# Reordering of the per-batch schedule on the Pool, Scalar and Vector engines, with the weight loads split over two DMA queues

A Trainium2 kernel in raw Bass, reviewed for correctness before it was run.

## The reference

~~~python
import numpy as np
import jax
import jax.numpy as jnp
def _softmax(x, axis=-1):
    return jax.nn.softmax(x, axis=axis)
def _gelu(x):
    return jax.nn.gelu(x, approximate=True)
def _silu(x):
    return jax.nn.silu(x)
def _sigmoid(x):
    return jax.nn.sigmoid(x)
def _layernorm(x, axis=-1, eps=1e-05):
    m = jnp.mean(x, axis=axis, keepdims=True)
    v = jnp.var(x, axis=axis, keepdims=True)
    return (x - m) / jnp.sqrt(v + eps)
def _scatter_add(tgt, idx, src, axis=0):
    return tgt.at[idx].add(src)
def _segment_sum(src, seg, n):
    return jax.ops.segment_sum(src, seg, n)
kernel_name = 'mk_xattn_ffn_d1_seqx_r4_925c16'
def setup_inputs(seed: int=0):
    np.random.seed(seed)
    _w = jnp.asarray
    def _rec_inputs():
        import jax
        import jax.numpy as jnp
        _rk = jax.random.key(seed)
        x = -0.0003929 + 0.9999 * jax.random.normal(jax.random.fold_in(_rk, 1), (32, 128, 1024), jnp.float32)
        _lenS = 128 - jax.random.randint(jax.random.fold_in(_rk, 7), (32,), 0, max(1, 128 // 4) + 1, jnp.int32)
        _lenS2 = 128 - jax.random.randint(jax.random.fold_in(_rk, 8), (32,), 0, max(1, 128 // 4) + 1, jnp.int32)
        _ctx_1024P = jax.random.normal(jax.random.fold_in(_rk, 11), (32, 16, 256), jnp.float32)
        _ctx_1024c = jax.random.dirichlet(jax.random.fold_in(_rk, 511), 0.3 * jnp.ones((16,), jnp.float32), (32, 128))
        _ctx_1024t = jnp.einsum('bsk,bkd->bsd', _ctx_1024c, _ctx_1024P)
        _ctx_1024t = _ctx_1024t * jax.lax.rsqrt(jnp.mean(jnp.square(_ctx_1024t)) + 1e-12) * 0.953939
        ctx_1024 = -1.39393e-06 + 0.999914 * (_ctx_1024t + 0.3 * jax.random.normal(jax.random.fold_in(_rk, 611), (32, 128, 256), jnp.float32))
        return (x, ctx_1024)
    x, ctx_1024 = _rec_inputs()
    def _L0_xattn_setup():
        import jax, jax.numpy as jnp
        import numpy as np
        import math
        DIM_V = 128
        key = jax.random.key(seed)
        k1, k2, k3, k4, k5, k6 = jax.random.split(key, 6)
        B, C, N, M = (8, DIM_V, 1024, 256)
        pcd_up = jax.random.normal(k1, (B, C, N), dtype=jnp.float32)
        pcd_down = jax.random.normal(k2, (B, C, M), dtype=jnp.float32)
        s = 1.0 / math.sqrt(C)
        Wq = jax.random.normal(k3, (C, C), dtype=jnp.float32) * s
        Wk = jax.random.normal(k4, (C, C), dtype=jnp.float32) * s
        Wv = jax.random.normal(k5, (C, C), dtype=jnp.float32) * s
        Wskip = jax.random.normal(k6, (C, C), dtype=jnp.float32) * s
        return {'pcd_up': pcd_up, 'pcd_down': pcd_down, 'Wq': Wq, 'Wk': Wk, 'Wv': Wv, 'Wskip': Wskip}
    _L0_xattn_all = _L0_xattn_setup()
    _L0_xattn_in = {k: v for k, v in _L0_xattn_all.items() if k in ('Wq', 'Wk', 'Wv', 'Wskip')}
    del _L0_xattn_all
    def _L0_ffn_setup():
        import jax, jax.numpy as jnp
        import numpy as np
        B, S, IN, OUT = (4, 512, 1024, 1024)
        def _dequant_weight(qweight, scales, zeros):
            low = qweight & 15
            high = qweight >> 4 & 15
            w_int = jnp.stack([low, high], axis=1).reshape(-1, qweight.shape[1])
            zp = jnp.round(zeros / scales)
            return (w_int.astype(jnp.float32) - zp.T) * scales.T
        key = jax.random.key(seed)
        k_x, k_q, k_s, k_z, k_b = jax.random.split(key, 5)
        x = jax.random.normal(k_x, (B, S, IN), dtype=jnp.float32)
        qweight = jax.random.randint(k_q, (IN // 2, OUT), 0, 64, dtype=jnp.int32)
        scales = jax.random.uniform(k_s, (OUT, 1), minval=0.01, maxval=0.05, dtype=jnp.float32)
        zeros = jax.random.normal(k_z, (OUT, 1), dtype=jnp.float32) * 0.1
        bias = jax.random.normal(k_b, (OUT,), dtype=jnp.float32) * 0.02
        return {'x': x, 'qweight': qweight, 'scales': scales, 'zeros': zeros, 'bias': bias}
    _L0_ffn_all = _L0_ffn_setup()
    _L0_ffn_in = {k: v for k, v in _L0_ffn_all.items() if k in ('qweight', 'scales', 'zeros', 'bias')}
    del _L0_ffn_all
    return {'x': x, 'ctx_1024': ctx_1024, 'L0_xattn_Wq': _L0_xattn_in['Wq'], 'L0_xattn_Wk': _L0_xattn_in['Wk'], 'L0_xattn_Wv': _L0_xattn_in['Wv'], 'L0_xattn_Wskip': _L0_xattn_in['Wskip'], 'L0_ffn_qweight': _L0_ffn_in['qweight'], 'L0_ffn_scales': _L0_ffn_in['scales'], 'L0_ffn_zeros': _L0_ffn_in['zeros'], 'L0_ffn_bias': _L0_ffn_in['bias']}
def reference(x, ctx_1024, L0_xattn_Wq, L0_xattn_Wk, L0_xattn_Wv, L0_xattn_Wskip, L0_ffn_qweight, L0_ffn_scales, L0_ffn_zeros, L0_ffn_bias):
    import jax
    import jax.numpy as jnp
    def _L0_xattn_ref(pcd_up, pcd_down, Wq, Wk, Wv, Wskip):
        import jax, jax.numpy as jnp
        import numpy as np
        import math
        DIM_V = 128
        q = jnp.einsum('oc,bcn->bon', Wq, pcd_up)
        k = jnp.einsum('oc,bcm->bom', Wk, pcd_down)
        v = jnp.einsum('oc,bcm->bom', Wv, pcd_down)
        C = q.shape[1]
        scale = jnp.sqrt(jnp.asarray(C, dtype=q.dtype))
        energy = jnp.einsum('bcn,bcm->bnm', q, k) / scale
        attention = jax.nn.softmax(energy, axis=-1)
        x = jnp.einsum('bnm,bcm->bcn', attention, v)
        skip = jnp.einsum('oc,bcn->bon', Wskip, pcd_up)
        return skip + x
    def _L0_ffn_ref(x, qweight, scales, zeros, bias):
        import jax, jax.numpy as jnp
        import numpy as np
        B, S, IN, OUT = (4, 512, 1024, 1024)
        def _dequant_weight(qweight, scales, zeros):
            low = qweight & 15
            high = qweight >> 4 & 15
            w_int = jnp.stack([low, high], axis=1).reshape(-1, qweight.shape[1])
            zp = jnp.round(zeros / scales)
            return (w_int.astype(jnp.float32) - zp.T) * scales.T
        w = _dequant_weight(qweight, scales, zeros)
        y = jnp.einsum('bsi,io->bso', x.astype(jnp.float32), w) + bias
        return y.astype(x.dtype)
    x = x + _L0_xattn_ref(_layernorm(x, axis=-1), ctx_1024, L0_xattn_Wq, L0_xattn_Wk, L0_xattn_Wv, L0_xattn_Wskip)
    x = x + _L0_ffn_ref(_layernorm(x, axis=-1), L0_ffn_qweight, L0_ffn_scales, L0_ffn_zeros, L0_ffn_bias)
    return x
_drawn_inputs = setup_inputs
def setup_inputs(seed=0):
    import zlib
    import numpy as np
    out = dict(_drawn_inputs(seed))
    spreads = {}
    factors = {'L0_ffn_zeros': 8.0, 'L0_ffn_bias': 8.0}
    for name, (base, spread) in spreads.items():
        noise = np.random.default_rng([zlib.crc32(name.encode()), seed]).standard_normal(out[name].shape)
        drawn = base * np.exp(spread * noise) if base else spread * noise
        out[name] = jnp.asarray(drawn.astype(out[name].dtype))
    for name, factor in factors.items():
        out[name] = (out[name] * factor).astype(out[name].dtype)
    return out
~~~

## The kernel before

This version passed the check below.

~~~python
import numpy as np
import concourse.bass as bass
from concourse import mybir
from contextlib import ExitStack
F32 = mybir.dt.float32
F32R = mybir.dt.float32r
F16 = mybir.dt.float16
I32 = mybir.dt.int32
ALU = mybir.AluOpType
ACT = mybir.ActivationFunctionType
AX = mybir.AxisListType
def xattn_ffn_program(nc, x, ctx_in, wq, wk, wv, wskip, qweight, scales, zeros, bias, out):
    B, C, N = x.shape
    M = ctx_in.shape[2]
    OUT = qweight.shape[1]
    P = nc.NUM_PARTITIONS
    HALF = 512
    HALVES = N // HALF
    NT = N // P
    MT = M // P
    CHUNKS = 4
    TPC = NT // CHUNKS
    KT = N // P
    QT = qweight.shape[0] // P
    ZT = OUT // P
    EPS = 1e-5
    XN_SCALE = 1024.0
    SM_SCALE = 1.0 / float(np.sqrt(np.float32(C)))
    ROUND = float(2 ** 23)
    es = ExitStack()
    with es:
        def sb(name, shape, dt=F32):
            return es.enter_context(nc.sbuf_tensor("sb_" + name, shape, dt))
        def pb(name, shape, dt=F32):
            return es.enter_context(nc.psum_tensor("ps_" + name, shape, dt))
        def sem(name):
            return es.enter_context(nc.semaphore("s_" + name))
        def sems(name, n):
            return [sem(f"{name}{k}") for k in range(n)]
        wq_sb, wk_sb, wv_sb, wskip_sb = (sb(n, [C, C]) for n in ("wq", "wk", "wv", "wskip"))
        KEY, VAL, SKIP = range(3)
        proj_hi = sb("proj_hi", [C, 3, C], F32R)
        proj_lo = sb("proj_lo", [C, 3, C], F32R)
        ident = sb("ident", [P, P])
        neg_half = sb("neg_half", [P, 1])
        q_sb = sb("q", [P, QT, OUT], I32)
        nib_sb = sb("nib", [P, 2, 2, OUT], I32)
        wf = sb("wf", [P, KT, OUT], F16)
        scale_row = sb("scale_row", [P, OUT])
        zps_row = sb("zps_row", [P, OUT])
        bias_row = sb("bias_row", [P, OUT])
        ones = sb("ones", [P, P])
        zp_sb = sb("zp", [P, 10, ZT])
        zp_small = sb("zp_small", [P, ZT], mybir.dt.uint32)
        zp_diag = sb("zp_diag", [P, ZT, P])
        x_sb = sb("x", [P, 2, N])
        ctx_sb = sb("ctx", [P, 2, M])
        ctx_hi, ctx_lo = (sb(n, [P, M], F32R) for n in ("ctx_hi", "ctx_lo"))
        xl = sb("xl", [P, N])
        xl_hi, xl_lo = (sb(n, [P, 2, N], F32R) for n in ("xl_hi", "xl_lo"))
        kv_hi, kv_lo = (sb(n, [P, 2, 2 * M], F32R) for n in ("kv_hi", "kv_lo"))
        prob = sb("prob", [P, CHUNKS, TPC, M])
        neg_max = sb("neg_max", [P, CHUNKS, TPC])
        esum = sb("esum", [P, CHUNKS, TPC])
        rsum = sb("rsum", [P, CHUNKS, TPC])
        pt_hi, pt_lo = (sb(n, [P, HALVES, MT, HALF], F32R) for n in ("pt_hi", "pt_lo"))
        x1 = sb("x1", [P, 2, N])
        xn = sb("xn", [P, N])
        xnt_hi, xnt_lo = (sb(n, [P, KT, P], F16) for n in ("xnt_hi", "xnt_lo"))
        rest = sb("rest", [P, 2, OUT])
        prod = sb("prod", [P, HALVES, HALF])
        o_sb = sb("o", [P, 2, OUT])
        st1, st2 = (sb(n, [P, HALVES, 6]) for n in ("st1", "st2"))
        mv1, mv2 = (sb(n, [P, 2]) for n in ("mv1", "mv2"))
        ve1, ve2, rstd1, rstd2 = (sb(n, [P, 1]) for n in ("ve1", "ve2", "rstd1", "rstd2"))
        nb1, nb2, rs2, spare = (sb(n, [P, 1]) for n in ("nb1", "nb2", "rs2", "spare"))
        ps_e = [pb(f"e{k}", [P, TPC, M]) for k in range(2)]
        ps_t = [pb(f"t{k}", [P, HALF]) for k in range(2)]
        ps_o = pb("o", [P, HALF])
        ps_kv = pb("kv", [P, 2 * M])
        ps_y = [pb(f"y{k}", [P, HALF]) for k in range(HALVES)]
        x_loaded, ctx_loaded, stored = sems("x_loaded", 2), sems("ctx_loaded", 2), sems("stored", 2)
        w_loaded, q_loaded, rows_loaded = sem("w_loaded"), sems("q_loaded", QT), sem("rows_loaded")
        ident_made, ident_zero = sem("ident_made"), sem("ident_zero")
        proj_done, proj_hi_done, proj_lo_done = sem("proj_done"), sem("proj_hi_done"), sem("proj_lo_done")
        nib_done, wf_done, zp_step, zs_loaded = sem("nib_done"), sem("wf_done"), sem("zp_step"), sem("zs_loaded")
        diag_done, zprow_done, rows_done = sem("diag_done"), sem("zprow_done"), sem("rows_done")
        mv1_done, st1_done, ve1_done, rstd1_done = (sem(n) for n in ("mv1", "st1", "ve1", "rstd1"))
        xl_done, xlhi_done, xllo_done = (sem(n) for n in ("xl", "xlhi", "xllo"))
        ctxhi_done, ctxlo_done, kv_done = sem("ctxhi"), sem("ctxlo"), sem("kv")
        kvhi_done, kvlo_done = sem("kvhi"), sem("kvlo")
        scores_done, max_done, exp_done = sems("scores", CHUNKS), sems("max", CHUNKS), sems("exp", CHUNKS)
        rsum_done, norm_done = sems("rsum", CHUNKS), sems("norm", CHUNKS)
        pt_done, pthi_done, ptlo_done = sems("pt", CHUNKS), sems("pthi", CHUNKS), sems("ptlo", CHUNKS)
        attn_done, x1_done = sems("attn", HALVES), sems("x1", HALVES)
        st2_done, mv2_done, ve2_done, rstd2_done = (sem(n) for n in ("st2", "mv2", "ve2", "rstd2"))
        nb1_done, nb2_done, xn_done = sem("nb1"), sem("nb2"), sem("xn")
        xnt_done, xnthi_done, xntlo_done = sems("xnt", HALVES), sems("xnthi", HALVES), sems("xntlo", HALVES)
        zpt_done, addx1_done, rest_done = sem("zpt"), sem("addx1"), sem("rest")
        y_done, prod_done, out_done = sems("y", HALVES), sems("prod", HALVES), sems("out", HALVES)
        def ran(b, back=0):
            return not isinstance(b, int) or 0 <= b - back < B
        def arrived(c, par, per=16):
            return (c - par) * (per // 2) + per
        def run_steps(eng, step):
            step(-1, 1)
            step(0, 0)
            step(1, 1)
            with eng.Fori(2, B - 3, 2) as b:
                step(b, 0)
                step(b + 1, 1)
            for b in range(B - 2, B + 2):
                step(b, b % 2)
        block = es.enter_context(nc.Block())
        @block.sync
        def _(sp):
            sp.dma_start(x_sb[:, 0, :], x[0, :, :]).then_inc(x_loaded[0], 16)
            sp.dma_start(ctx_sb[:, 0, :], ctx_in[0, :, :]).then_inc(ctx_loaded[0], 16)
            q_tiles = qweight.rearrange("(t p) o -> p t o", p=P)
            for t in range(QT):
                sp.dma_start(q_sb[:, t, :], q_tiles[:, t, :]).then_inc(q_loaded[t], 16)
                if t == 1:
                    sp.dma_start(x_sb[:, 1, :], x[1, :, :]).then_inc(x_loaded[1], 16)
                    sp.dma_start(ctx_sb[:, 1, :], ctx_in[1, :, :]).then_inc(ctx_loaded[1], 16)
            for row, src in ((scale_row, scales), (bias_row, bias)):
                sp.dma_start(row[:, :], src.broadcast_to((P, OUT))).then_inc(rows_loaded, 16)
            def step(b, par):
                q = b - 2
                if ran(q):
                    sp.wait_ge(out_done[0], q + 1)
                    sp.dma_start(out[q, :, 0:HALF], o_sb[:, par, 0:HALF]).then_inc(stored[par], 16)
                if ran(b) and ran(b + 2):
                    sp.wait_ge(ctxlo_done, b + 1)
                    sp.dma_start(ctx_sb[:, par, :], ctx_in[b + 2, :, :]).then_inc(ctx_loaded[par], 16)
                if ran(q):
                    sp.wait_ge(out_done[1], q + 1)
                    sp.dma_start(out[q, :, HALF:OUT], o_sb[:, par, HALF:OUT]).then_inc(stored[par], 16)
                if ran(b) and ran(b + 2):
                    sp.wait_ge(x1_done[1], b + 1)
                    sp.dma_start(x_sb[:, par, :], x[b + 2, :, :]).then_inc(x_loaded[par], 16)
            run_steps(sp, step)
            for par in range(2):
                sp.wait_ge(stored[par], 32 * (B // 2))
        @block.gpsimd
        def _(pool):
            pool.memset(ident[:, :], 0.0).then_inc(ident_zero, 1)
            pool.memset(ones[:, :], 1.0).then_inc(ident_made, 1)
            pool.memset(neg_half[:, :], -0.5).then_inc(ident_zero, 1)
            pool.wait_ge(ident_zero, 2)
            pool.affine_select(out=ident[:, :], in_=ident[:, :], compare_op=ALU.not_equal, fill=1.0,
                               base=0, pattern=[[-1, P]], channel_multiplier=1).then_inc(ident_made, 1)
            pool.wait_ge(ident_made, 2)
            def write_out(q, par, h):
                pool.wait_ge(prod_done[h], q + 1)
                if h == 0:
                    pool.wait_ge(rest_done, q + 1)
                    if ran(q, 2):
                        pool.wait_ge(stored[par], arrived(q - 2, par, 32))
                cols = slice(h * HALF, (h + 1) * HALF)
                pool.tensor_tensor(o_sb[:, par, cols], prod[:, h, :], rest[:, par, cols],
                                   ALU.add).then_inc(out_done[h], 1)
            def step(b, par):
                n, p, q = b + 1, b - 1, b - 2
                if ran(q):
                    write_out(q, par, 0)
                if ran(p):
                    r = rest[:, 1 - par, :]
                    pool.wait_ge(zpt_done, p + 1)
                    pool.tensor_tensor(r, r, x1[:, 1 - par, :], ALU.add).then_inc(addx1_done, 1)
                if ran(n):
                    pool.wait_ge(ve1_done, n + 1)
                    pool.tensor_tensor(rstd1[:, :], ve1[:, :], neg_half[:, :], ALU.pow).then_inc(rstd1_done, 1)
                    pool.wait_ge(ctxhi_done, n + 1)
                    pool.tensor_tensor(ctx_lo[:, :], ctx_sb[:, 1 - par, :], ctx_hi[:, :].bitcast(F32),
                                       ALU.subtract).then_inc(ctxlo_done, 1)
                if ran(p):
                    pool.wait_ge(addx1_done, p + 1)
                    if isinstance(p, int) and p == 0:
                        pool.wait_ge(rows_loaded, 32)
                    pool.tensor_tensor(r, r, bias_row[:, :], ALU.add).then_inc(rest_done, 1)
                if ran(q):
                    write_out(q, par, 1)
                if ran(n):
                    pool.wait_ge(xlhi_done, n + 1)
                    pool.tensor_tensor(xl_lo[:, 1 - par, :], xl[:, :], xl_hi[:, 1 - par, :].bitcast(F32),
                                       ALU.subtract).then_inc(xllo_done, 1)
                if ran(b):
                    pool.wait_ge(ve2_done, b + 1)
                    pool.tensor_tensor(rstd2[:, :], ve2[:, :], neg_half[:, :], ALU.pow).then_inc(rstd2_done, 1)
            run_steps(pool, step)
        @block.scalar
        def _(act):
            for k, src in enumerate((zeros, scales)):
                act.dma_start(zp_sb[:, k, :], src.rearrange("a (p t) -> (a p) t", t=ZT)).then_inc(zs_loaded, 16)
            for dst, src in ((wk_sb, wk), (wq_sb, wq), (wv_sb, wv), (wskip_sb, wskip)):
                act.dma_start(dst[:, :], src).then_inc(w_loaded, 16)
            for k in (KEY, VAL, SKIP):
                act.wait_ge(proj_done, 3)
                act.activation(proj_hi[:, k, :], ps_t[0][:, k * C:(k + 1) * C], ACT.Copy,
                               scale=SM_SCALE if k == KEY else 1.0).then_inc(proj_hi_done, 1)
            def exps(b, j):
                act.wait_ge(max_done[j], b + 1)
                if ran(b, 1):
                    act.wait_ge(pt_done[j], b)
                for t in range(TPC):
                    done = act.activation(prob[:, j, t, :], ps_e[j % 2][:, t, :], ACT.Exp,
                                          bias=neg_max[:, j, t:t + 1], accum_out=esum[:, j, t:t + 1])
                done.then_inc(exp_done[j], 1)
            def probs_hi(b, j):
                h, cols = j // 2, slice((j % 2) * TPC * P, (j % 2 + 1) * TPC * P)
                act.wait_ge(pt_done[j], b + 1)
                if ran(b, 1):
                    act.wait_ge(attn_done[h], b)
                act.activation(pt_hi[:, h, :, cols], ps_t[j % 2][:, :].rearrange("p (m n) -> p m n", m=MT),
                               ACT.Copy).then_inc(pthi_done[j], 1)
            def xn_hi(p, h):
                act.wait_ge(xnt_done[h], p + 1)
                if h == 0 and ran(p, 1):
                    act.wait_ge(y_done[1], p)
                act.activation(xnt_hi[:, 4 * h:4 * h + 4, :], ps_t[h][:, :].rearrange("p (k r) -> p k r", r=P),
                               ACT.Copy).then_inc(xnthi_done[h], 1)
            def unpack(t):
                act.wait_ge(nib_done, t + 1)
                act.activation(wf[:, 2 * t:2 * t + 2, :], nib_sb[:, t % 2, :, :], ACT.Copy).then_inc(wf_done, 1)
            def step(b, par):
                n, p = b + 1, b - 1
                if ran(p):
                    act.wait_ge(nb2_done, p + 1)
                    if ran(p, 1):
                        act.wait_ge(xnt_done[1], p)
                    act.activation(xn[:, :], x1[:, 1 - par, :], ACT.Identity, bias=nb2[:, :],
                                   scale=rstd2[:, :], accum_out=rs2[:, :]).then_inc(xn_done, 1)
                if ran(b):
                    exps(b, 0)
                if ran(p):
                    act.wait_ge(xn_done, p + 1)
                    if ran(p, 2):
                        act.wait_ge(out_done[1], p - 1)
                    if isinstance(p, int) and p == 0:
                        act.wait_ge(rows_done, 2)
                    act.activation(rest[:, 1 - par, :], zps_row[:, :], ACT.Copy,
                                   scale=rs2[:, :]).then_inc(zpt_done, 1)
                if ran(b):
                    exps(b, 1)
                if ran(n):
                    act.wait_ge(ctx_loaded[1 - par], arrived(n, 1 - par))
                    if ran(n, 1):
                        act.wait_ge(kv_done, n)
                    act.activation(ctx_hi[:, :], ctx_sb[:, 1 - par, :], ACT.Copy).then_inc(ctxhi_done, 1)
                if ran(b):
                    exps(b, 2)
                    probs_hi(b, 0)
                    exps(b, 3)
                    probs_hi(b, 1)
                if ran(b):
                    probs_hi(b, 2)
                if ran(n):
                    act.wait_ge(nb1_done, n + 1)
                    if ran(n, 1):
                        act.wait_ge(xllo_done, n)
                    act.activation(xl[:, :], x_sb[:, 1 - par, :], ACT.Identity, bias=nb1[:, :],
                                   scale=rstd1[:, :]).then_inc(xl_done, 1)
                if ran(b):
                    probs_hi(b, 3)
                if ran(p):
                    xn_hi(p, 0)
                if ran(n):
                    act.wait_ge(xl_done, n + 1)
                    act.activation(xl_hi[:, 1 - par, :], xl[:, :], ACT.Copy).then_inc(xlhi_done, 1)
                if ran(p):
                    xn_hi(p, 1)
                if ran(n):
                    act.wait_ge(kv_done, n + 1)
                    if ran(n, 2):
                        act.wait_ge(attn_done[1], n - 1)
                    act.activation(kv_hi[:, 1 - par, :], ps_kv[:, :], ACT.Copy).then_inc(kvhi_done, 1)
                if isinstance(b, int) and b < 1:
                    unpack(2 * b + 2)
                    unpack(2 * b + 3)
            run_steps(act, step)
        @block.vector
        def _(dve):
            def stats1(n, par, h):
                if h == 0:
                    dve.wait_ge(x_loaded[par], arrived(n, par))
                last = dve.bn_stats(st1[:, h, :], x_sb[:, par, h * HALF:(h + 1) * HALF])
                if h == HALVES - 1:
                    last.then_inc(st1_done, 1)
            def aggregate1(n):
                dve.wait_ge(st1_done, n + 1)
                dve.tensor_copy(spare[:, :], st1[:, 0, 0:1])
                dve.bn_aggr(mv1[:, :], st1[:, :, :]).then_inc(mv1_done, 1)
            def variance1(n):
                dve.wait_ge(mv1_done, n + 1)
                dve.tensor_scalar(ve1[:, :], mv1[:, 1:2], EPS, 1.0, ALU.add, ALU.mult).then_inc(ve1_done, 1)
            def offset1(n):
                dve.wait_ge(rstd1_done, n + 1)
                if ran(n, 1):
                    dve.wait_ge(xl_done, n)
                dve.scalar_tensor_tensor(nb1[:, :], mv1[:, 0:1], -1.0, rstd1[:, :], ALU.mult,
                                         ALU.mult).then_inc(nb1_done, 1)
            def row_max(b, j):
                dve.wait_ge(scores_done[j], b + 1)
                dve.tensor_reduce(neg_max[:, j, :], ps_e[j % 2][:, :, :], AX.X, ALU.max,
                                  negate=True).then_inc(max_done[j], 1)
            def invert(b, j):
                dve.wait_ge(exp_done[j], b + 1)
                dve.reciprocal(rsum[:, j, :], esum[:, j, :]).then_inc(rsum_done[j], 1)
            def normalise(b, j):
                dve.wait_ge(rsum_done[j], b + 1)
                for t in range(TPC):
                    last = dve.tensor_scalar(prob[:, j, t, :], prob[:, j, t, :], rsum[:, j, t:t + 1], None,
                                             ALU.mult)
                last.then_inc(norm_done[j], 1)
            def probs_lo(b, j):
                h, cols = j // 2, slice((j % 2) * TPC * P, (j % 2 + 1) * TPC * P)
                dve.wait_ge(pthi_done[j], b + 1)
                dve.tensor_tensor(pt_lo[:, h, :, cols], ps_t[j % 2][:, :].rearrange("p (m n) -> p m n", m=MT),
                                  pt_hi[:, h, :, cols].bitcast(F32), ALU.subtract).then_inc(ptlo_done[j], 1)
            def scale_product(q, h):
                dve.wait_ge(y_done[h], q + 1)
                if ran(q, 1):
                    dve.wait_ge(out_done[h], q)
                dve.tensor_tensor(prod[:, h, :], ps_y[h][:, :], scale_row[:, h * HALF:(h + 1) * HALF],
                                  ALU.mult).then_inc(prod_done[h], 1)
            def residual(b, par, h):
                cols = slice(h * HALF, (h + 1) * HALF)
                dve.wait_ge(attn_done[h], b + 1)
                if h == 0 and ran(b, 2):
                    dve.wait_ge(addx1_done, b - 1)
                dve.tensor_tensor(x1[:, par, cols], ps_o[:, :], x_sb[:, par, cols],
                                  ALU.add).then_inc(x1_done[h], 1)
            def stats2(b, par, h):
                dve.wait_ge(x1_done[h], b + 1)
                last = dve.bn_stats(st2[:, h, :], x1[:, par, h * HALF:(h + 1) * HALF])
                if h == HALVES - 1:
                    last.then_inc(st2_done, 1)
            def moments2(b):
                dve.wait_ge(st2_done, b + 1)
                dve.tensor_copy(spare[:, :], st2[:, 0, 0:1])
                dve.bn_aggr(mv2[:, :], st2[:, :, :]).then_inc(mv2_done, 1)
                dve.wait_ge(mv2_done, b + 1)
                dve.tensor_scalar(ve2[:, :], mv2[:, 1:2], EPS, XN_SCALE ** -2, ALU.add,
                                  ALU.mult).then_inc(ve2_done, 1)
            def offset2(b):
                dve.wait_ge(rstd2_done, b + 1)
                if ran(b, 1):
                    dve.wait_ge(xn_done, b)
                dve.scalar_tensor_tensor(nb2[:, :], mv2[:, 0:1], -1.0, rstd2[:, :], ALU.mult,
                                         ALU.mult).then_inc(nb2_done, 1)
            def xn_lo(p, h):
                dve.wait_ge(xnthi_done[h], p + 1)
                dve.tensor_tensor(xnt_lo[:, 4 * h:4 * h + 4, :], ps_t[h][:, :].rearrange("p (k r) -> p k r", r=P),
                                  xnt_hi[:, 4 * h:4 * h + 4, :], ALU.subtract).then_inc(xntlo_done[h], 1)
            def nibbles(t):
                dve.wait_ge(q_loaded[t], 16)
                if t >= 2:
                    dve.wait_ge(wf_done, t - 1)
                dve.tensor_scalar(nib_sb[:, t % 2, 0, :], q_sb[:, t, :], 15, None, ALU.bitwise_and)
                dve.tensor_scalar(nib_sb[:, t % 2, 1, :], q_sb[:, t, :], 4, 15, ALU.logical_shift_right,
                                  ALU.bitwise_and).then_inc(nib_done, 1)
            def zero_points():
                count = [0]
                def link(ins):
                    count[0] += 1
                    ins.then_inc(zp_step, 1)
                    dve.wait_ge(zp_step, count[0])
                def cut(hi, lo, v):
                    link(dve.tensor_scalar(hi.bitcast(I32), v.bitcast(I32), -4096, None, ALU.bitwise_and))
                    link(dve.tensor_tensor(lo, v, hi, ALU.subtract))
                z, s, recip, quot, qh, ql, sh, sl, rem, tmp = (zp_sb[:, k, :] for k in range(10))
                dve.wait_ge(zs_loaded, 32)
                link(dve.reciprocal(recip, s))
                link(dve.tensor_tensor(quot, z, recip, ALU.mult))
                cut(qh, ql, quot)
                cut(sh, sl, s)
                for n, (u, v) in enumerate(((qh, sh), (qh, sl), (ql, sh), (ql, sl))):
                    link(dve.tensor_tensor(tmp, u, v, ALU.mult))
                    link(dve.tensor_tensor(rem, z if n == 0 else rem, tmp, ALU.subtract))
                link(dve.tensor_tensor(tmp, rem, recip, ALU.mult))
                link(dve.tensor_tensor(quot, quot, tmp, ALU.add))
                link(dve.scalar_tensor_tensor(qh, quot, -1.0, quot, ALU.mult, ALU.max))
                link(dve.tensor_scalar(zp_small[:, :], qh, ROUND, None, ALU.is_lt))
                link(dve.tensor_scalar(qh, qh, ROUND, ROUND, ALU.add, ALU.subtract))
                link(dve.tensor_scalar(ql, quot, 0.0, 2.0, ALU.is_ge, ALU.mult))
                link(dve.tensor_scalar(ql, ql, 1.0, None, ALU.subtract))
                link(dve.tensor_tensor(qh, qh, ql, ALU.mult))
                link(dve.copy_predicated(quot, zp_small[:, :], qh))
                link(dve.scalar_tensor_tensor(rem, quot, -1.0 / XN_SCALE, s, ALU.mult, ALU.mult))
                dve.wait_ge(ident_made, 2)
                for t in range(ZT):
                    last = dve.tensor_scalar(zp_diag[:, t, :], ident[:, :], rem[:, t:t + 1], None, ALU.mult)
                last.then_inc(diag_done, 1)
            def zero_point_row():
                dve.wait_ge(zprow_done, 1)
                row = zps_row[:, :].rearrange("m (p t) -> m t p", t=ZT)
                for h in range(HALVES):
                    last = dve.tensor_copy(row[:, 4 * h:4 * h + 4, :],
                                           ps_y[h][:, :].rearrange("m (t p) -> m t p", p=P))
                last.then_inc(rows_done, 1)
                dve.wait_ge(rows_loaded, 32)
                dve.tensor_scalar(scale_row[:, :], scale_row[:, :], 1.0 / XN_SCALE, None,
                                  ALU.mult).then_inc(rows_done, 1)
            def step(b, par):
                n, p, q = b + 1, b - 1, b - 2
                first = isinstance(b, int) and b == 0
                if isinstance(b, int) and b == -1:
                    zero_points()
                    for k in (KEY, VAL, SKIP):
                        dve.wait_ge(proj_hi_done, 3)
                        dve.scalar_tensor_tensor(proj_lo[:, k, :], ps_t[0][:, k * C:(k + 1) * C],
                                                 SM_SCALE if k == KEY else 1.0,
                                                 proj_hi[:, k, :].bitcast(F32), ALU.mult,
                                                 ALU.subtract).then_inc(proj_lo_done, 1)
                if ran(b):
                    row_max(b, 0)
                if ran(q):
                    scale_product(q, 0)
                if ran(b):
                    invert(b, 0)
                    row_max(b, 1)
                    normalise(b, 0)
                if ran(n):
                    stats1(n, 1 - par, 0)
                if ran(b):
                    invert(b, 1)
                    row_max(b, 2)
                    normalise(b, 1)
                if ran(n):
                    stats1(n, 1 - par, 1)
                if ran(b):
                    invert(b, 2)
                    row_max(b, 3)
                if ran(n):
                    aggregate1(n)
                if ran(b):
                    probs_lo(b, 0)
                if ran(n):
                    variance1(n)
                if ran(b):
                    normalise(b, 2)
                    invert(b, 3)
                    probs_lo(b, 1)
                if ran(n):
                    offset1(n)
                if ran(b):
                    normalise(b, 3)
                if ran(q):
                    scale_product(q, 1)
                if ran(b):
                    probs_lo(b, 2)
                if ran(b):
                    residual(b, par, 0)
                    probs_lo(b, 3)
                if ran(b):
                    stats2(b, par, 0)
                if ran(p):
                    xn_lo(p, 0)
                    xn_lo(p, 1)
                if isinstance(b, int) and b == -1:
                    nibbles(0)
                    zero_point_row()
                if ran(n):
                    dve.wait_ge(kvhi_done, n + 1)
                    dve.tensor_tensor(kv_lo[:, 1 - par, :], ps_kv[:, :], kv_hi[:, 1 - par, :].bitcast(F32),
                                      ALU.subtract).then_inc(kvlo_done, 1)
                if isinstance(b, int) and b < 1:
                    nibbles(b + 2)
                if ran(b):
                    residual(b, par, 1)
                    stats2(b, par, 1)
                    moments2(b)
                    offset2(b)
                if first:
                    nibbles(3)
            run_steps(dve, step)
        @block.tensor
        def _(pe):
            HI_LO = ((0, 0), (0, 1), (1, 0))
            proj, ctx_p = (proj_hi, proj_lo), (ctx_hi, ctx_lo)
            xl_p, kv_p, pt_p, xnt_p = (xl_hi, xl_lo), (kv_hi, kv_lo), (pt_hi, pt_lo), (xnt_hi, xnt_lo)
            pe.wait_ge(w_loaded, 64)
            pe.wait_ge(ident_made, 2)
            pe.matmul(ps_t[0][:, 0:C], wk_sb[:, :], wq_sb[:, :], start=True, stop=True).then_inc(proj_done, 1)
            pe.transpose(ps_t[0][:, C:2 * C], wv_sb[:, :], ident[:, :]).then_inc(proj_done, 1)
            pe.transpose(ps_t[0][:, 2 * C:3 * C], wskip_sb[:, :], ident[:, :]).then_inc(proj_done, 1)
            pe.wait_ge(diag_done, 1)
            for t in range(ZT):
                last = pe.matmul(ps_y[t // 4][:, (t % 4) * P:(t % 4 + 1) * P], ones[:, :], zp_diag[:, t, :],
                                 start=True, stop=True)
            last.then_inc(zprow_done, 1)
            def scores(b, par, j):
                if j >= 2:
                    pe.wait_ge(exp_done[j - 2], b + 1)
                elif ran(b, 1):
                    pe.wait_ge(exp_done[j + 2], b)
                for t in range(TPC):
                    cols = slice((j * TPC + t) * P, (j * TPC + t + 1) * P)
                    for n, (s, m) in enumerate(HI_LO):
                        last = pe.matmul(ps_e[j % 2][:, t, :], xl_p[s][:, par, cols], kv_p[m][:, par, 0:M],
                                         start=n == 0, stop=n == 2)
                last.then_inc(scores_done[j], 1)
            def transpose_probs(b, j):
                pe.wait_ge(norm_done[j], b + 1)
                if j >= 2:
                    pe.wait_ge(ptlo_done[j - 2], b + 1)
                elif ran(b, 1):
                    pe.wait_ge(ptlo_done[j + 2], b)
                if j < 2 and ran(b, 2):
                    pe.wait_ge(xntlo_done[j], b - 1)
                for m in range(MT):
                    for t in range(TPC):
                        last = pe.transpose(ps_t[j % 2][:, (m * TPC + t) * P:(m * TPC + t + 1) * P],
                                            prob[:, j, t, m * P:(m + 1) * P], ident[:, :])
                last.then_inc(pt_done[j], 1)
            def skip(b, par, h):
                cols = slice(h * HALF, (h + 1) * HALF)
                if h == 1:
                    pe.wait_ge(x1_done[0], b + 1)
                elif ran(b, 1):
                    pe.wait_ge(x1_done[1], b)
                for n, (s, m) in enumerate(HI_LO):
                    pe.matmul(ps_o[:, :], proj[s][:, SKIP, :], xl_p[m][:, par, cols], start=n == 0, stop=False)
            def attend(b, par, h):
                pe.wait_ge(ptlo_done[2 * h + 1], b + 1)
                for k in range(MT):
                    for n, (s, m) in enumerate(HI_LO):
                        last = pe.matmul(ps_o[:, :], kv_p[s][:, par, M + k * P:M + (k + 1) * P],
                                         pt_p[m][:, h, k, :], start=False, stop=k == MT - 1 and n == 2)
                last.then_inc(attn_done[h], 1)
            def transpose_xn(b, p, h):
                pe.wait_ge(xn_done, p + 1)
                if ran(b):
                    pe.wait_ge(ptlo_done[2 + h], b + 1)
                else:
                    pe.wait_ge(xntlo_done[h], p)
                for k in range(4):
                    t, e = (4 * h + k) // 2, k % 2
                    last = pe.transpose(ps_t[h][:, k * P:(k + 1) * P],
                                        xn[:, 2 * P * t + e:2 * P * (t + 1):2], ident[:, :])
                last.then_inc(xnt_done[h], 1)
            def ffn(c, h, g):
                if g == 0:
                    if h == 0:
                        pe.wait_ge(xntlo_done[0], c + 1)
                    if ran(c, 1):
                        pe.wait_ge(prod_done[h], c)
                if g == 2 and h == 0:
                    pe.wait_ge(xntlo_done[1], c + 1)
                if isinstance(c, int) and c == 0 and h == 0:
                    pe.wait_ge(wf_done, g + 1)
                    pe.wait_ge(rows_done, 2)
                for kt in (2 * g, 2 * g + 1):
                    for s in range(2):
                        last = pe.matmul(ps_y[h][:, :], xnt_p[s][:, kt, :], wf[:, kt, h * HALF:(h + 1) * HALF],
                                         start=kt == 0 and s == 0, stop=kt == KT - 1 and s == 1)
                if g == 3:
                    last.then_inc(y_done[h], 1)
            def keys_values(n, par):
                pe.wait_ge(ctxlo_done, n + 1)
                if ran(n, 1):
                    pe.wait_ge(kvlo_done, n)
                for k, (s, m) in enumerate(HI_LO):
                    pe.matmul(ps_kv[:, 0:M], proj[s][:, KEY, :], ctx_p[m][:, :], start=k == 0, stop=k == 2)
                for t in range(MT):
                    for k, (s, m) in enumerate(HI_LO):
                        last = pe.matmul(ps_kv[:, M + t * P:M + (t + 1) * P], ctx_p[s][:, t * P:(t + 1) * P],
                                         proj[m][:, VAL, :], start=k == 0, stop=k == 2)
                last.then_inc(kv_done, 1)
            def step(b, par):
                n, p, q = b + 1, b - 1, b - 2
                if isinstance(b, int) and b == -1:
                    pe.wait_ge(proj_lo_done, 3)
                if ran(b):
                    pe.wait_ge(kvlo_done, b + 1)
                    pe.wait_ge(xllo_done, b + 1)
                    scores(b, par, 0)
                if ran(q):
                    ffn(q, 0, 3)
                if ran(b):
                    scores(b, par, 1)
                if ran(q):
                    ffn(q, 1, 0)
                if ran(b):
                    scores(b, par, 2)
                if ran(q):
                    ffn(q, 1, 1)
                if ran(b):
                    transpose_probs(b, 0)
                    scores(b, par, 3)
                if ran(q):
                    ffn(q, 1, 2)
                if ran(b):
                    transpose_probs(b, 1)
                    skip(b, par, 0)
                if ran(q):
                    ffn(q, 1, 3)
                if ran(b):
                    transpose_probs(b, 2)
                    attend(b, par, 0)
                    transpose_probs(b, 3)
                if ran(p):
                    transpose_xn(b, p, 0)
                if ran(n):
                    keys_values(n, 1 - par)
                if ran(p):
                    transpose_xn(b, p, 1)
                if ran(b):
                    skip(b, par, 1)
                    attend(b, par, 1)
                if ran(p):
                    for g in range(3):
                        ffn(p, 0, g)
            run_steps(pe, step)
_INS = ["x", "ctx_1024", "L0_xattn_Wq", "L0_xattn_Wk", "L0_xattn_Wv", "L0_xattn_Wskip",
        "L0_ffn_qweight", "L0_ffn_scales", "L0_ffn_zeros", "L0_ffn_bias"]
def kernel(**inputs):
    import concourse.bacc as bacc
    from concourse.bass_utils import run_bass_kernel_spmd
    nc = bacc.Bacc("TRN2", target_bir_lowering=False, num_devices=1)
    arrays, args = {}, []
    for name in _INS:
        a = np.ascontiguousarray(inputs[name])
        if name in ("L0_ffn_scales", "L0_ffn_zeros", "L0_ffn_bias"):
            a = a.reshape(1, -1)
        arrays[f"in_{name}_dram"] = a
        args.append(nc.dram_tensor(f"in_{name}_dram", a.shape, mybir.dt.from_np(a.dtype), kind="ExternalInput").ap())
    shape = inputs["x"].shape
    out = nc.dram_tensor("out_dram", shape, mybir.dt.float32, kind="ExternalOutput").ap()
    xattn_ffn_program(nc, *args, out)
    r = run_bass_kernel_spmd(nc, [arrays], core_ids=[0])
    return r.results[0]["out_dram"]
~~~

## The change

The change shortens the start-up and evens out the steady state of a hand-synchronised software pipeline. Two of the four weight loads move to the sync queue so that they are issued alongside the scalar queue's loads. On the Scalar engine the first group of exponentials, `exps(b, 0)`, now comes ahead of the second layer norm. On the Vector engine the FFN epilogue of batch b-2 (`scale_product`) and on the Pool engine the residual additions of batch b-1 move later, so that attention work on the critical path goes first, and the nibble unpacking is spread through step 0.

~~~diff
--- before.py
+++ after.py
@@ -113,8 +113,10 @@
                 step(b, b % 2)
         block = es.enter_context(nc.Block())
         @block.sync
         def _(sp):
+            sp.dma_start(wk_sb[:, :], wk).then_inc(w_loaded, 16)
+            sp.dma_start(wq_sb[:, :], wq).then_inc(w_loaded, 16)
             sp.dma_start(x_sb[:, 0, :], x[0, :, :]).then_inc(x_loaded[0], 16)
             sp.dma_start(ctx_sb[:, 0, :], ctx_in[0, :, :]).then_inc(ctx_loaded[0], 16)
             q_tiles = qweight.rearrange("(t p) o -> p t o", p=P)
             for t in range(QT):
@@ -162,38 +164,38 @@
             def step(b, par):
                 n, p, q = b + 1, b - 1, b - 2
                 if ran(q):
                     write_out(q, par, 0)
-                if ran(p):
-                    r = rest[:, 1 - par, :]
-                    pool.wait_ge(zpt_done, p + 1)
-                    pool.tensor_tensor(r, r, x1[:, 1 - par, :], ALU.add).then_inc(addx1_done, 1)
                 if ran(n):
                     pool.wait_ge(ve1_done, n + 1)
                     pool.tensor_tensor(rstd1[:, :], ve1[:, :], neg_half[:, :], ALU.pow).then_inc(rstd1_done, 1)
                     pool.wait_ge(ctxhi_done, n + 1)
                     pool.tensor_tensor(ctx_lo[:, :], ctx_sb[:, 1 - par, :], ctx_hi[:, :].bitcast(F32),
                                        ALU.subtract).then_inc(ctxlo_done, 1)
+                if ran(q):
+                    write_out(q, par, 1)
+                if ran(p):
+                    r = rest[:, 1 - par, :]
+                    pool.wait_ge(zpt_done, p + 1)
+                    pool.tensor_tensor(r, r, x1[:, 1 - par, :], ALU.add).then_inc(addx1_done, 1)
+                if ran(n):
+                    pool.wait_ge(xlhi_done, n + 1)
+                    pool.tensor_tensor(xl_lo[:, 1 - par, :], xl[:, :], xl_hi[:, 1 - par, :].bitcast(F32),
+                                       ALU.subtract).then_inc(xllo_done, 1)
                 if ran(p):
                     pool.wait_ge(addx1_done, p + 1)
                     if isinstance(p, int) and p == 0:
                         pool.wait_ge(rows_loaded, 32)
                     pool.tensor_tensor(r, r, bias_row[:, :], ALU.add).then_inc(rest_done, 1)
-                if ran(q):
-                    write_out(q, par, 1)
-                if ran(n):
-                    pool.wait_ge(xlhi_done, n + 1)
-                    pool.tensor_tensor(xl_lo[:, 1 - par, :], xl[:, :], xl_hi[:, 1 - par, :].bitcast(F32),
-                                       ALU.subtract).then_inc(xllo_done, 1)
                 if ran(b):
                     pool.wait_ge(ve2_done, b + 1)
                     pool.tensor_tensor(rstd2[:, :], ve2[:, :], neg_half[:, :], ALU.pow).then_inc(rstd2_done, 1)
             run_steps(pool, step)
         @block.scalar
         def _(act):
             for k, src in enumerate((zeros, scales)):
                 act.dma_start(zp_sb[:, k, :], src.rearrange("a (p t) -> (a p) t", t=ZT)).then_inc(zs_loaded, 16)
-            for dst, src in ((wk_sb, wk), (wq_sb, wq), (wv_sb, wv), (wskip_sb, wskip)):
+            for dst, src in ((wv_sb, wv), (wskip_sb, wskip)):
                 act.dma_start(dst[:, :], src).then_inc(w_loaded, 16)
             for k in (KEY, VAL, SKIP):
                 act.wait_ge(proj_done, 3)
                 act.activation(proj_hi[:, k, :], ps_t[0][:, k * C:(k + 1) * C], ACT.Copy,
@@ -223,16 +225,28 @@
                 act.wait_ge(nib_done, t + 1)
                 act.activation(wf[:, 2 * t:2 * t + 2, :], nib_sb[:, t % 2, :, :], ACT.Copy).then_inc(wf_done, 1)
             def step(b, par):
                 n, p = b + 1, b - 1
+                if ran(b):
+                    exps(b, 0)
                 if ran(p):
                     act.wait_ge(nb2_done, p + 1)
                     if ran(p, 1):
                         act.wait_ge(xnt_done[1], p)
                     act.activation(xn[:, :], x1[:, 1 - par, :], ACT.Identity, bias=nb2[:, :],
                                    scale=rstd2[:, :], accum_out=rs2[:, :]).then_inc(xn_done, 1)
                 if ran(b):
-                    exps(b, 0)
+                    exps(b, 1)
+                if ran(n):
+                    act.wait_ge(ctx_loaded[1 - par], arrived(n, 1 - par))
+                    if ran(n, 1):
+                        act.wait_ge(kv_done, n)
+                    act.activation(ctx_hi[:, :], ctx_sb[:, 1 - par, :], ACT.Copy).then_inc(ctxhi_done, 1)
+                if ran(b):
+                    exps(b, 2)
+                    probs_hi(b, 0)
+                    exps(b, 3)
+                    probs_hi(b, 1)
                 if ran(p):
                     act.wait_ge(xn_done, p + 1)
                     if ran(p, 2):
                         act.wait_ge(out_done[1], p - 1)
@@ -240,21 +254,11 @@
                         act.wait_ge(rows_done, 2)
                     act.activation(rest[:, 1 - par, :], zps_row[:, :], ACT.Copy,
                                    scale=rs2[:, :]).then_inc(zpt_done, 1)
                 if ran(b):
-                    exps(b, 1)
-                if ran(n):
-                    act.wait_ge(ctx_loaded[1 - par], arrived(n, 1 - par))
-                    if ran(n, 1):
-                        act.wait_ge(kv_done, n)
-                    act.activation(ctx_hi[:, :], ctx_sb[:, 1 - par, :], ACT.Copy).then_inc(ctxhi_done, 1)
-                if ran(b):
-                    exps(b, 2)
-                    probs_hi(b, 0)
-                    exps(b, 3)
-                    probs_hi(b, 1)
-                if ran(b):
                     probs_hi(b, 2)
+                if isinstance(b, int) and b == 0:
+                    unpack(2)
                 if ran(n):
                     act.wait_ge(nb1_done, n + 1)
                     if ran(n, 1):
                         act.wait_ge(xllo_done, n)
@@ -273,11 +277,13 @@
                     act.wait_ge(kv_done, n + 1)
                     if ran(n, 2):
                         act.wait_ge(attn_done[1], n - 1)
                     act.activation(kv_hi[:, 1 - par, :], ps_kv[:, :], ACT.Copy).then_inc(kvhi_done, 1)
-                if isinstance(b, int) and b < 1:
-                    unpack(2 * b + 2)
-                    unpack(2 * b + 3)
+                if isinstance(b, int) and b == -1:
+                    unpack(0)
+                    unpack(1)
+                if isinstance(b, int) and b == 0:
+                    unpack(3)
             run_steps(act, step)
         @block.vector
         def _(dve):
             def stats1(n, par, h):
@@ -334,12 +340,13 @@
                 dve.wait_ge(x1_done[h], b + 1)
                 last = dve.bn_stats(st2[:, h, :], x1[:, par, h * HALF:(h + 1) * HALF])
                 if h == HALVES - 1:
                     last.then_inc(st2_done, 1)
-            def moments2(b):
+            def aggregate2(b):
                 dve.wait_ge(st2_done, b + 1)
                 dve.tensor_copy(spare[:, :], st2[:, 0, 0:1])
                 dve.bn_aggr(mv2[:, :], st2[:, :, :]).then_inc(mv2_done, 1)
+            def variance2(b):
                 dve.wait_ge(mv2_done, b + 1)
                 dve.tensor_scalar(ve2[:, :], mv2[:, 1:2], EPS, XN_SCALE ** -2, ALU.add,
                                   ALU.mult).then_inc(ve2_done, 1)
             def offset2(b):
@@ -413,10 +420,8 @@
                                                  proj_hi[:, k, :].bitcast(F32), ALU.mult,
                                                  ALU.subtract).then_inc(proj_lo_done, 1)
                 if ran(b):
                     row_max(b, 0)
-                if ran(q):
-                    scale_product(q, 0)
                 if ran(b):
                     invert(b, 0)
                     row_max(b, 1)
                     normalise(b, 0)
@@ -444,36 +449,40 @@
                 if ran(n):
                     offset1(n)
                 if ran(b):
                     normalise(b, 3)
-                if ran(q):
-                    scale_product(q, 1)
+                if first:
+                    nibbles(2)
                 if ran(b):
                     probs_lo(b, 2)
-                if ran(b):
                     residual(b, par, 0)
                     probs_lo(b, 3)
-                if ran(b):
                     stats2(b, par, 0)
                 if ran(p):
                     xn_lo(p, 0)
+                if ran(q):
+                    scale_product(q, 0)
+                if ran(p):
                     xn_lo(p, 1)
+                if ran(q):
+                    scale_product(q, 1)
+                if first:
+                    nibbles(3)
                 if isinstance(b, int) and b == -1:
                     nibbles(0)
                     zero_point_row()
                 if ran(n):
                     dve.wait_ge(kvhi_done, n + 1)
                     dve.tensor_tensor(kv_lo[:, 1 - par, :], ps_kv[:, :], kv_hi[:, 1 - par, :].bitcast(F32),
                                       ALU.subtract).then_inc(kvlo_done, 1)
-                if isinstance(b, int) and b < 1:
-                    nibbles(b + 2)
+                if isinstance(b, int) and b == -1:
+                    nibbles(1)
                 if ran(b):
                     residual(b, par, 1)
                     stats2(b, par, 1)
-                    moments2(b)
+                    aggregate2(b)
+                    variance2(b)
                     offset2(b)
-                if first:
-                    nibbles(3)
             run_steps(dve, step)
         @block.tensor
         def _(pe):
             HI_LO = ((0, 0), (0, 1), (1, 0))
~~~

## The check

The check is the build for the chip, then a run in the instruction-level simulator with its race detector on. The run must end, and the outputs must be finite and agree with the reference within bounds. The ways it can end:

A. it passes
B. a data race: two accesses to the same memory (SBUF, PSUM or DRAM) that nothing orders, a PSUM bank conflict among them
C. a semaphore race: a wait that different increments can meet, or an increment or clear that is not ordered with a wait and can change what the wait sees
D. deadlock or hang: instructions wait on each other for ever, whether the build finds the cycle, the simulator stops, or the run times out
E. NaN or inf turns up in an output or on the way
F. wrong values: finite, but they differ from the reference by more than the check allows
G. a read of memory that was never written or still holds another tile's data, or an access out of bounds
H. the build refuses the kernel: no space, an operand or instruction that the hardware rules do not allow, or a check of the builder such as low-precision accumulation
I. the chip stops the program with an error

## The review, before the run

The arithmetic, tile shapes and PE program are unchanged. The risk is in the new program orders, because each engine's queue is in order and every dependency is a hand-written semaphore.

**Weight loads.** `w_loaded` now receives 2 x 16 from sync and 2 x 16 from scalar. The only wait is `pe.wait_ge(w_loaded, 64)`, the full total, so no subset of increments can meet it. Safe.

**Nibbles.**
- `nibbles(2)` writes slot 0 after `wf_done` >= 1, and `nibbles(3)` writes slot 1 after `wf_done` >= 2. Both counts come from `unpack(0)` and `unpack(1)` in step -1.
- In step 0, `unpack(2)` follows `probs_hi(0,2)` on ACT, and DVE issues `nibbles(2)` before `probs_lo(0,2)`. There is no cycle.
- `unpack(3)` waits for `nib_done` 4, which DVE reaches before `kv_lo`. Safe.
- `ffn(0,0,3)` runs inside the loop without a `wf_done` wait. It stays ordered because PE has already waited on step-1 `exp_done` increments, which ACT issues after `unpack(3)`.

**rest, rs2, rstd2, xn.**
- `zpt` still follows `xn_done`.
- Pool's `rstd2(b)` still follows its wait on `zpt_done` >= b, so ACT has finished reading the old `rstd2`.
- `rest` gets x1 and then bias, guarded by `addx1_done`. Safe.

**rstd1.** Pool's previous `xl_lo` waited on `xlhi_done`, so ACT's read of the old value is over. Safe.

**Steps -1, 0 and 1.** With integer b, `ran(q)` is false for q = -3, -2 and -1, so the moved `scale_product` and `write_out` are not emitted. Tracing PE, ACT, DVE and Pool through these steps finds every wait met by earlier work.

**Step 2, the first trip of `Fori(2, B - 3, 2)`.** Here q = 0, p = 1 and n = 3, and this place deserves the least trust.

Pool's step still opens with `write_out(q, par, 0)`. Its first instruction is `pool.wait_ge(prod_done[h], q + 1)`, so `prod_done[0]` >= 1. Only after that does Pool reach `pool.wait_ge(ve1_done, n + 1)` and the `ALU.pow` that increments `rstd1_done`.

The only increment of `prod_done[0]` is in DVE's `scale_product(q, 0)`. The old code issued it directly after `row_max(b, 0)`. The new code issues it after `xn_lo(p, 0)`, far below `offset1(n)`.

`offset1(3)` executes `dve.wait_ge(rstd1_done, n + 1)`, so it needs `rstd1_done` >= 4. Pool has incremented that semaphore once in each of steps -1, 0 and 1, so it stands at 3. The fourth increment is the step-2 `pow`, behind `write_out(0, 0, 0)`.

- DVE stops at `offset1(3)` with `rstd1_done` = 3, and `scale_product(0, 0)` is behind it.
- Pool stops at `write_out(0, 0, 0)` with `prod_done[0]` = 0, and the `pow` is behind it.

Neither can move. The Trainium skill's page "PSUM — Partial Sum Buffer" says that the VectorE and GpSimdE queues are strict FIFO, so no later instruction can overtake. PE does deliver `y_done[0]` through `ffn(0,0,3)`, but DVE never reaches the wait that uses it. SP is also stuck, on `out_done[0]` >= 1. Inside the loop `ran` is always true, so nothing skips either wait.

The old order had no such cycle because `scale_product(q, 0)` preceded `offset1(n)`. Keeping it there, or moving `write_out(q, par, 0)` below the `rstd1` block on Pool, would break this cycle.

**Earlier failures.** No new unordered access appears in steps -1 to 1. No new operand form or allocation could make the build refuse the kernel. Values never become an issue because no output is stored.

Chances: A 2%, B 1%, C 1%, D 94%, E 0.5%, F 0.5%, G 0.5%, H 0.3%, I 0.2%.

Forecast: D

## The result

The version deadlocked.

~~~text
DeadlockException: Deadlock detected!
simulate(): machine quiescent with 5 timeline(s) still parked — deadlock:
  core 0 I-1510: parked on SemWait { wait: SyncWait { sync_type: semaphore, id: 155, ant_name: Some("s_norm3"), wait_mode: sem_ge_reg, wait_value: None, wait_reg: Some("PE_tmp_1421") }, receive_overhead_ns: 12 }
  core 0 I-200: parked on SemWait { wait: SyncWait { sync_type: semaphore, id: 190, ant_name: Some("s_prod0"), wait_mode: sem_ge_reg, wait_value: None, wait_reg: Some("Pool_tmp_197") }, receive_overhead_ns: 8 }
  core 0 I-2056: parked on SemWait { wait: SyncWait { sync_type: semaphore, id: 192, ant_name: Some("s_out0"), wait_mode: sem_ge_reg, wait_value: None, wait_reg: Some("SP_tmp_77") }, receive_overhead_ns: 0 }
  core 0 I-453: parked on SemWait { wait: SyncWait { sync_type: semaphore, id: 176, ant_name: Some("s_nb1"), wait_mode: sem_ge_reg, wait_value: None, wait_reg: Some("Activation_tmp_450") }, receive_overhead_ns: 4 }
  core 0 I-907: parked on SemWait { wait: SyncWait { sync_type: semaphore, id: 127, ant_name: Some("s_rstd1"), wait_mode: sem_ge_reg, wait_value: None, wait_reg: Some("DVE_tmp_890") }, receive_overhead_ns: 11 }
  Core 0: PL waits for DVE, DVE waits for PL.
  The program has branches, so an instruction said to be still to come may never run.
  Core 0: PL is stuck at I-200 (EventSemaphore, just before kernel.py:162): s_prod0 (Sem190) is 0 and must be >= 1. DVE I-929 (TensorTensor, kernel.py:330) would add 1, but comes 11 instructions after I-907, where DVE is stuck; 5 more instructions would add to it.
  Core 0: DVE is stuck at I-907 (EventSemaphore, just before kernel.py:306): s_rstd1 (Sem127) is 3 and must be >= 4. PL I-212 (TensorTensor, kernel.py:170) would add 1, but comes 4 instructions after I-200, where PL is stuck; 2 more instructions would add to it.
  Core 0: SP is stuck at I-2056 (FusedRegOps, just before kernel.py:133): s_out0 (Sem192) is 0 and must be >= 1. PL I-208 (TensorTensor, kernel.py:162) would add 1, but comes 2 instructions after I-200, where PL is stuck; 5 more instructions would add to it.
  Core 0: PE is stuck at I-1510 (EventSemaphore, just before kernel.py:522): s_norm3 (Sem155) is 2 and must be >= 3. DVE I-911 (TensorScalarPtr, kernel.py:318) would add 1, but comes 3 instructions after I-907, where DVE is stuck; 3 more instructions would add to it.
[cut]
~~~

## The repair

A later version passed the same check. Against the failing version:

~~~diff
--- before.py
+++ after.py
@@ -128,15 +128,14 @@
                 sp.dma_start(row[:, :], src.broadcast_to((P, OUT))).then_inc(rows_loaded, 16)
             def step(b, par):
                 q = b - 2
-                if ran(q):
-                    sp.wait_ge(out_done[0], q + 1)
-                    sp.dma_start(out[q, :, 0:HALF], o_sb[:, par, 0:HALF]).then_inc(stored[par], 16)
                 if ran(b) and ran(b + 2):
                     sp.wait_ge(ctxlo_done, b + 1)
                     sp.dma_start(ctx_sb[:, par, :], ctx_in[b + 2, :, :]).then_inc(ctx_loaded[par], 16)
                 if ran(q):
-                    sp.wait_ge(out_done[1], q + 1)
-                    sp.dma_start(out[q, :, HALF:OUT], o_sb[:, par, HALF:OUT]).then_inc(stored[par], 16)
+                    for h in range(HALVES):
+                        sp.wait_ge(out_done[h], q + 1)
+                        cols = slice(h * HALF, (h + 1) * HALF)
+                        sp.dma_start(out[q, :, cols], o_sb[:, par, cols]).then_inc(stored[par], 16)
                 if ran(b) and ran(b + 2):
                     sp.wait_ge(x1_done[1], b + 1)
                     sp.dma_start(x_sb[:, par, :], x[b + 2, :, :]).then_inc(x_loaded[par], 16)
@@ -163,16 +162,12 @@
                                    ALU.add).then_inc(out_done[h], 1)
             def step(b, par):
                 n, p, q = b + 1, b - 1, b - 2
-                if ran(q):
-                    write_out(q, par, 0)
                 if ran(n):
                     pool.wait_ge(ve1_done, n + 1)
                     pool.tensor_tensor(rstd1[:, :], ve1[:, :], neg_half[:, :], ALU.pow).then_inc(rstd1_done, 1)
                     pool.wait_ge(ctxhi_done, n + 1)
                     pool.tensor_tensor(ctx_lo[:, :], ctx_sb[:, 1 - par, :], ctx_hi[:, :].bitcast(F32),
                                        ALU.subtract).then_inc(ctxlo_done, 1)
-                if ran(q):
-                    write_out(q, par, 1)
                 if ran(p):
                     r = rest[:, 1 - par, :]
                     pool.wait_ge(zpt_done, p + 1)
@@ -181,6 +176,9 @@
                     pool.wait_ge(xlhi_done, n + 1)
                     pool.tensor_tensor(xl_lo[:, 1 - par, :], xl[:, :], xl_hi[:, 1 - par, :].bitcast(F32),
                                        ALU.subtract).then_inc(xllo_done, 1)
+                if ran(q):
+                    write_out(q, par, 0)
+                    write_out(q, par, 1)
                 if ran(p):
                     pool.wait_ge(addx1_done, p + 1)
                     if isinstance(p, int) and p == 0:
~~~

## Which parts matter

Each of these was run through the same check:

- the repair without its part at lines 131 to 133 (from `if ran(q):`) of the failing version: failed with a data race ("RaceCondition: Single-core race (core 0) / WRITE(out_dram) without proper synchronization with prior op WRITE(out_dram) that updates s_stored0 to 16, but this WRITE only waited on s_stored0 >= 0. Both are SDMA packets (numbered per (queue, engine) ring, over the whole run, in the order their producers registered them): prior is packets on HWDGE queue of SP (qSPDynamicHW) engines 0,1,2,3,4,5,6,7,8,9,10,11,12,13,14,15 (#16 on engine 0); current is packets on HWDGE queue of SP (qSPDynamicHW) engines 0,1,2,3,4,5,6,7,8,9,10,11,12,13,14,15 (#18 on engine 0): s")
- the repair without its part at lines 174 to 175 (from `if ran(q):`) of the failing version: failed with a data race ("RaceCondition: Single-core race (core 0) / WRITE(sb_o) without proper synchronization with prior op WRITE(sb_o) which is Pool instruction #25, but this WRITE is only synchronized with Pool instructions through #24. / Prior Instruction I-206 :  PL TensorTensor wait:S[s_prod1]>=R[Pool_tmp_203] out=[dt.float32@sb_o_set+512:[[2048, 128], [1, 512]]] in=[dt.float32@sb_prod_set+512:[[1024, 128], [1, 512]], dt.float32@sb_rest_set+512:[[2048, 128], [1, 512]]] op=AluOpType.add  update:S[s_out1]++1")
- only the part of the repair at lines 131 to 133 (from `if ran(q):`) of the failing version: deadlocked, as before
- only the part of the repair at lines 138 to 139 (from `sp.wait_ge(out_done[1], q + 1)`) of the failing version: deadlocked, as before
- only the part of the repair at lines 166 to 167 (from `if ran(q):`) of the failing version: deadlocked, as before
- only the part of the repair at lines 174 to 175 (from `if ran(q):`) of the failing version: deadlocked, as before

## Why

**The fault.** Two engine programs wait on each other across step 2, the first trip of the `Fori` loop.

Code order on DVE: `offset1(n)` with its `dve.wait_ge(rstd1_done, n + 1)` comes first. `scale_product(q, 0)`, the only increment of `prod_done[0]`, now comes after `xn_lo(p, 0)`.

Code order on Pool: `write_out(q, par, 0)` with its `pool.wait_ge(prod_done[h], q + 1)` comes first. The `ALU.pow` that increments `rstd1_done` comes after it.

In step 2, q = 0 and n = 3. Pool has issued the `pow` in steps -1, 0 and 1, and `write_out` was not emitted there because q was negative. So `rstd1_done` is 3.

DVE needs 4 and stops. Pool needs `prod_done[0]` >= 1, finds 0 and stops. Each increment sits behind the other engine's wait.

The tool gives these numbers: "s_prod0 (Sem190) is 0 and must be >= 1" with I-929 "11 instructions after I-907", and "s_rstd1 (Sem127) is 3 and must be >= 4" with I-212 "4 instructions after I-200".

The other three engines are victims. PE waits on `s_norm3` and ACT on `s_nb1`, both produced by DVE at or after `offset1`. SP waits on `s_out0`, which Pool would increment in the blocked `write_out`.

The old DVE order had `scale_product(q, 0)` directly after `row_max(b, 0)`, ahead of `offset1(n)`, so Pool's early wait was harmless. The change moved the producer on DVE and left the consumer at the top of Pool's step.

**The repair.** Removing `write_out(q, par, 0)` from the top of Pool's step and issuing it after `xl_lo` puts the `pow` first. DVE then passes `offset1`, reaches `scale_product(q, 0)`, and Pool's later wait is met. This cures the cycle; it does not silence a check.

The runs of parts need care, because the repair moves code and each run takes only one end of a move.

- Keeping lines 131 to 133, or lines 174 to 175, beside the rest of the repair performs the same store or the same `write_out` twice. The races reported, on `out_dram` and on `sb_o`, fit that duplication. They do not show that the old positions were wrong.
- Both runs nevertheless reached writes of `sb_o` or `out_dram`. The failing version never did, since `s_out0` was still 0. One thing they share is that `write_out(q, par, 0)` follows the `pow`. In the first, SP's early wait on `out_done[0]` was still present; in the second, so was the early `write_out(q, par, 1)`. Neither is part of the observed cycle.
- The parts at 131 to 133, 138 to 139 and 174 to 175, each alone, leave Pool's first `write_out` in place, so the cycle remains.
- The part at 166 to 167 alone deletes `write_out(q, par, 0)` and puts it nowhere else. Nothing then increments `out_done[0]`, and SP waits for it. That run deadlocked too, but its full message is not printed.

By code order, moving only `write_out(q, par, 0)` to just after the `ctx_lo` instruction should be enough to break the cycle: nothing DVE needs before `scale_product(q, 1)` in the same step lies on Pool after that point (not run). Restoring DVE's early `scale_product(q, 0)` should also break this cycle (not run).

SP's new order lets the context load go out ahead of that step's stores. By reading, this serves timing.

**Not settled.** No run isolates the single move, so whether the other moves are needed for a full pass is argued from code only.

## On a chip

The fault would hang a chip as well: the waits are part of the emitted program, and the Trainium skill's page "PSUM — Partial Sum Buffer" says the VectorE and GpSimdE queues are strict FIFO, so neither increment can overtake the blocked wait. The run would be expected to end in an execution timeout; no run on a chip is shown.

## The review in hindsight

The forecast was right, and so was the cause. The deciding step was to write down, for step 2, what stands before what on each engine: `offset1(3)` ahead of `scale_product(0, 0)` on DVE, and `write_out(0, 0, 0)` ahead of the `pow` on Pool. It then put in the counts, `rstd1_done` = 3 against 4 and `prod_done[0]` = 0 against 1. The tool reports exactly those four numbers, and SP on `s_out0` as predicted.

Two things helped. The review noted that `write_out` and `scale_product` are not emitted in steps -1, 0 and 1, so the first place where the two orders meet is the first loop trip. It also checked that PE had already supplied `y_done[0]`, which left only the two-engine cycle.

A small gap: the review did not name where PE and ACT would stop, `s_norm3` and `s_nb1`. Both follow from DVE being held at `offset1`, and the conclusion does not depend on them.

## What to carry to other kernels

When an increment is moved later in one in-order queue, list every wait on it in the other queues, and check that nothing placed after such a wait is needed before the increment's new position. Do this at the first step where all pipeline stages are active, because the prologue steps may emit neither side of the cycle. When judging a repair by its parts, remember that half of a move either duplicates or deletes an operation, so that run may fail for a reason of its own.
